# A change to a kernel

A Trainium2 kernel in Tile for eight cores. Each change is traced through the code before it is run; then its result is given, and at the end why.

## The inputs

From the reference program:

~~~python
kernel_name = 'mk_adaln_d1_jaxref_r8_393ffe'
~~~

The reference program's inputs, by name, type and shape, before any split over the cores:

~~~text
L0_attn_x: bfloat16 [8, 512, 128]
L0_attn_Wq: bfloat16 [4, 128, 128]
L0_attn_bq: bfloat16 [4, 128]
L0_attn_Wk: bfloat16 [4, 128, 128]
L0_attn_bk: bfloat16 [4, 128]
L0_attn_Wv: bfloat16 [4, 128, 128]
L0_attn_bv: bfloat16 [4, 128]
L0_attn_Wo: bfloat16 [4, 128, 128]
L0_attn_bo: bfloat16 [4, 128]
L0_attn_W1: bfloat16 [4, 128, 512]
L0_attn_b1: bfloat16 [4, 512]
L0_attn_W2: bfloat16 [4, 512, 128]
L0_attn_b2: bfloat16 [4, 128]
L0_attn_g1: bfloat16 [4, 128]
L0_attn_be1: bfloat16 [4, 128]
L0_attn_g2: bfloat16 [4, 128]
L0_attn_be2: bfloat16 [4, 128]
L0_attn_gf: bfloat16 [128]
L0_attn_bef: bfloat16 [128]
L0_ffn_router_w: bfloat16 [128, 16]
L0_ffn_router_b: bfloat16 [16]
L0_ffn_w_gate: bfloat16 [16, 128, 176]
L0_ffn_w_up: bfloat16 [16, 128, 176]
L0_ffn_w_down: bfloat16 [16, 176, 128]
L0_ffn_sw_gate: bfloat16 [128, 176]
L0_ffn_sw_up: bfloat16 [128, 176]
L0_ffn_sw_down: bfloat16 [176, 128]
L0_c: bfloat16 [8, 128]
L0_wmod: bfloat16 [128, 768]
~~~

## The kernel

This version passes the check below. Parts that the changes do not touch are left out, as marked.

~~~python
import numpy as np
import ml_dtypes
import concourse.bass as bass
import concourse.tile as tile
from concourse import mybir
BF = mybir.dt.bfloat16
F32 = mybir.dt.float32
FR = mybir.dt.float32r
ALU = mybir.AluOpType
AF = mybir.ActivationFunctionType
AX = mybir.AxisListType
L = 4
NE = 16
FF = 176
CAP = 640.0
LIFT = 0.0
TRIES = 1
DENSE_ = 0.0
ACT_SET = "natural_log_exp_and_others"
def input_shard_spec():
    ax = ("core_a", "core_b", "hbm")
    return {"L0_attn_x": (ax, None, None), "L0_c": (ax, None)}
class Buf:
    def __init__(self, make=None, tile=None, ready=0.0):
        self.make, self.t, self.ready = make, tile, ready
        self.writers, self.readers = [], []
        self.psum = False
    def __getitem__(self, k):
        return self.t[k]
class Op:
    __slots__ = ("eng", "cost", "fn", "deps", "users", "prio", "nleft", "ready", "end", "bufs", "table", "idx", "bias", "psum", "inner", "wc")
class Planner:
    LAT = 0.17
    SAME = {"PE": 0.0, "DVE": 0.07, "ACT": 0.06, "POOL": 0.06}
    SWITCH = 1.3
    SLACK, FILL, START, DENSE = 0.1, 0.27, 4.0, DENSE_
    def __init__(self, nbanks):
        self.ops, self.done = [], {}
        self.free = {"PE": 0.0, "DVE": 0.0, "ACT": 0.0, "POOL": 0.0}
        self.banks = [0.0] * nbanks
        self.table = None
        self.lift = 0.0
        self.filler = None
        self.cols = []
    def op(self, eng, cost, fn, r=(), w=(), pw=(), after=(), table=None, bias=0.0, wc=None):
        o = Op()
        o.eng, o.cost, o.fn, o.table, o.bias = eng, cost, fn, table, bias + self.lift
        deps = set(after)
        ready = 0.0
        for b in r:
            deps.update(b.writers)
            ready = max(ready, b.ready)
        for b in w:
            deps.update(b.writers)
            deps.update(b.readers)
        for b in r:
            b.readers.append(o)
        for b in list(w) + list(pw):
            b.writers.append(o)
        o.deps, o.ready = deps, ready
        o.wc = cost / 0.00053 if wc is None else wc
        o.bufs = list(dict.fromkeys(list(r) + list(w) + list(pw)))
        o.end = None
        o.idx = len(self.ops)
        self.ops.append(o)
        return o
    def _plan(self, ops, noise):
        nleft = [len(o.inner) for o in ops]
        ready = [o.ready for o in ops]
        end = [0.0] * len(ops)
        free = dict(self.free)
        banks = list(self.banks)
        table = self.table
# ... lines 74 to 83 left out
        order = []
        while len(order) < len(ops):
# ... lines 86 to 121 left out
            if e == "PE" and self.filler:
# ... lines 123 to 129 left out
                if st > self.START and sum(c for _, c in cols) < self.DENSE:
                    fill += 1
                    if st - t < self.FILL:
                        st = t + self.FILL
                    cols.append((st, 512))
                cols.append((st + o.cost, o.wc))
            end[i] = free[e] = st + o.cost
            order.append((i, fill))
            for b in o.bufs:
                left[b] -= 1
                if b.psum and left[b] == 0:
                    banks[bank[b]] = end[i] + self.LAT
            for u in o.users:
                nleft[u] -= 1
                ready[u] = max(ready[u], end[i] + (self.SAME[e] if ops[u].eng == e else self.LAT))
                if nleft[u] == 0:
                    avail[ops[u].eng].append(u)
        return max(end), order, bank, end, free, banks, table, cols
    def run(self, tries=1):
        ops, self.ops = self.ops, []
        pos = {o: i for i, o in enumerate(ops)}
        for o in ops:
            o.users = []
            o.psum = [b for b in o.bufs if b.psum]
        for o in ops:
            o.inner = [d for d in o.deps if d.end is None]
            for d in o.inner:
                d.users.append(pos[o])
            for d in o.deps:
                if d.end is not None:
                    o.ready = max(o.ready, d.end + (self.SAME[o.eng] if d.eng == o.eng else self.LAT))
        for o in reversed(ops):
            o.prio = o.cost + max([ops[u].prio + (self.SAME[o.eng] if ops[u].eng == o.eng else self.LAT) for u in o.users], default=0.0)
        rng = np.random.default_rng(1)
        best, noise = None, np.ones(len(ops))
        for t in range(tries):
            cur = noise if t == 0 else noise * np.exp(0.03 * rng.standard_normal(len(ops)) * (rng.random(len(ops)) < 0.3))
            r = self._plan(ops, cur)
            if r is not None and (best is None or r[0] <= best[0]):
                best, noise = r, cur
        assert best is not None, "no operation can run"
        _, order, bank, end, self.free, self.banks, self.table, self.cols = best
        for i, fill in order:
            o = ops[i]
            o.end = end[i]
            for _ in range(fill):
                self.filler()
            for b in o.bufs:
                if b.t is None and (b.make is not None):
                    b.t = b.make(bank[b]) if b.psum else b.make()
            o.fn()
        return best[0]
def _constants():
    p = np.arange(128)
    ident = np.eye(128)
# ... lines 185 to 200 left out
    return np.concatenate(cols, axis=1).astype(ml_dtypes.bfloat16), off
def kernel(tc, ins, outs):
    nc = tc.nc
    out = outs[0]
    V, S, T, G = nc.vector, nc.scalar, nc.tensor, nc.gpsimd
    pid = nc.sync.partition_id()
    I = {k.replace("L0_", ""): v for k, v in ins.items()}
    cnp, coff = _constants()
    cdram = nc.inline_tensor(cnp, name="consts")
    rm = (np.arange(8)[None, :] < np.arange(8)[:, None]).astype(np.float32)
    rdram = nc.inline_tensor(rm, name="rankmask")
    s3 = np.zeros((3, 512), np.float32)
    s3[0, :256] = 1.0
    s3[1, 256:] = 1.0
    s3[2, :] = 1.0
    sdram = nc.inline_tensor(s3.astype(ml_dtypes.bfloat16), name="halves")
    from contextlib import ExitStack
    with ExitStack() as es:
        P = lambda name, bufs, **k: es.enter_context(tc.tile_pool(name=name, bufs=bufs, **k))
        cp = P("const", 1)
        wp = P("work", 2)
        sp = P("small", 4)
        ps = P("psum", 1, space=bass.MemoryType.PSUM)
        pl = Planner(7)
        warm = cp.tile([128, 512], BF, name="warm")
        V.memset(warm[:], 1.0)
        sink = ps.tile([128, 512], F32, tag="sink", name="sink")
        pl.filler = lambda: T.matmul(sink[:], lhsT=warm[:, 0:128], rhs=warm[:], start=True, stop=True)
        op = pl.op
        A = lambda n, b=0: 0.09 + 0.00078 * n + (0.09 if b else 0)
        D = lambda n: 0.07 + 0.00104 * n
        Q = lambda n: 0.07 + 0.00052 * n
        M = lambda n: 0.00053 * n
        def psb(name, dt=F32, cols=512):
            b = Buf(make=lambda bank: ps.tile([128, cols], dt, tag="b%d" % bank, name=name))
            b.psum = True
            return b
        def wbuf(shape, dt, tag, bufs=2):
            return Buf(make=lambda: wp.tile(shape, dt, tag=tag, name=tag, bufs=bufs))
        def cbuf(shape, dt, name, ready=0.0):
            return Buf(tile=cp.tile(shape, dt, name=name), ready=ready)
# ... lines 242 to 247 left out
        CT = cbuf([128, cnp.shape[1]], BF, "consts_sb", 3.2)
        nc.sync.dma_start(out=CT[:], in_=cdram[:, :])
        sel3 = cbuf([3, 512], BF, "sel3", 4.0)
        b3 = cbuf([3, L * 128], BF, "b3", 4.5)
# ... lines 252 to 254 left out
        QN = ["attn_Wq", "attn_Wk", "attn_Wv", "attn_Wo"]
# ... lines 256 to 282 left out
        nc.sync.dma_start(out=rows[:, 0, :], in_=I["attn_g2"][L - 1:L, :].to_broadcast([128, 128]))
        nc.sync.dma_start(out=rows[:, 1, :], in_=I["attn_be2"][L - 1:L, :].to_broadcast([128, 128]))
        nc.sync.dma_start(out=rows[:, 2, :], in_=I["attn_gf"][:].unsqueeze(0).to_broadcast([128, 128]))
        nc.sync.dma_start(out=rows[:, 3, :], in_=I["attn_bef"][:].unsqueeze(0).to_broadcast([128, 128]))
        xN2 = cbuf([128, 2, 2, 128], BF, "xN2", 22.0)
        nc.sync.dma_start(out=xN2[:], in_=I["attn_x"][0, :, :].rearrange("(s p j) d -> p s j d", s=2, j=2))
        rw = cbuf([128, NE], BF, "rw", 22.0)
        rb = cbuf([1, NE], BF, "rb", 22.0)
        nc.sync.dma_start(out=rw[:], in_=I["ffn_router_w"][:, :])
        nc.sync.dma_start(out=rb[:], in_=I["ffn_router_b"][:].unsqueeze(0))
        rmask = cbuf([128, 8], F32, "rmask", 22.0)
        nc.sync.dma_start(out=rmask[:], in_=rdram[bass.ds(pid, 1), :].to_broadcast([128, 8]))
        gA = cbuf([128, 17, 128], BF, "gA", 40.0)
        uA = cbuf([128, 17, 128], BF, "uA", 40.0)
        gB = cbuf([128, 18, 64], BF, "gB", 40.0)
        uB = cbuf([128, 18, 64], BF, "uB", 40.0)
        dA = cbuf([128, 17, 128], BF, "dA", 40.0)
        dB = cbuf([128, 9, 128], BF, "dB", 40.0)
        C = lambda n: CT[:, coff[n][0]:coff[n][1]]
        ident, keep, neg, hm, kvm, upper, ones, lower = (C(n) for n in ("ident", "keep", "neg", "hm", "kvm", "upper", "ones", "lower"))
        keep8 = keep.unsqueeze(1).to_broadcast([128, 8, 64])
        neg8 = neg.unsqueeze(1).to_broadcast([128, 8, 64])
        mhalf = cbuf([128, 4], F32, "mhalf")
        V.memset(mhalf[:], -0.5)
# ... lines 307 to 310 left out
        hmf = cbuf([128, 4], F32, "hmf")
        op("POOL", 0.2, lambda: G.tensor_copy(out=hmf[:], in_=hm), [CT], [hmf])
        epr = cbuf([1, 32], F32, "epr")
        G.memset(epr[:], 1e-6)
# ... lines 315 to 317 left out
        for s in range(2):
            op("POOL", 0.6, lambda s=s: G.memset(V18[s][:], 0.0), [], [V18[s]], bias=-500.0)
            op("POOL", 0.2, lambda s=s: (G.memset(V18[s][0:64, :, :, 0, 8:9], 1.0), G.memset(V18[s][64:128, :, :, 1, 8:9], 1.0)), [], [V18[s]], bias=-500.0)
        V9 = []
        for s in range(2):
            V9.append([])
            for i in range(2):
                t = cbuf([128, 2, 16, 9], BF, "v9_%d%d" % (s, i))
                op("POOL", 0.35, lambda t=t: G.memset(t[:], 1.0), [], [t], bias=-500.0 - 100 * i)
                V9[s].append(t)
        def expert_zero():
            G.memset(gB[:, :, 48:64], 0.0)
            G.memset(gB[:, 17, 0:48], 0.0)
            G.memset(uB[:, :, 48:64], 0.0)
            G.memset(uB[:, 17, 0:48], 0.0)
            G.memset(dB[32:64, :, :], 0.0)
            G.memset(dB[96:128, :, :], 0.0)
            G.memset(dB[64:96, 8, :], 0.0)
        zero = op("POOL", 4.0, expert_zero, [], [gB, uB, dB], bias=-1000.0)
        zero.ready = 15.0
        def expert_loads():
            for (a, b, w, sw) in ((gA, gB, "ffn_w_gate", "ffn_sw_gate"), (uA, uB, "ffn_w_up", "ffn_sw_up")):
                nc.sync.dma_start(out=a[:, 0:16, :], in_=I[w][:, :, 0:128].rearrange("e d f -> d e f"))
                nc.sync.dma_start(out=b[:, 0:16, 0:48], in_=I[w][:, :, 128:176].rearrange("e d f -> d e f"))
                nc.sync.dma_start(out=a[:, 16, :], in_=I[sw][:, 0:128])
                nc.sync.dma_start(out=b[:, 16, 0:48], in_=I[sw][:, 128:176])
            nc.sync.dma_start(out=dA[:, 0:16, :], in_=I["ffn_w_down"][:, 0:128, :].rearrange("e f d -> f e d"))
            wdB = I["ffn_w_down"][:, 128:176, :].rearrange("(i two) f d -> two f i d", two=2)
            nc.sync.dma_start(out=dB[0:48, 0:8, :], in_=wdB[0])
            nc.sync.dma_start(out=dB[64:112, 0:8, :], in_=wdB[1])
            nc.sync.dma_start(out=dA[:, 16, :], in_=I["ffn_sw_down"][0:128, :])
            nc.sync.dma_start(out=dB[0:48, 8, :], in_=I["ffn_sw_down"][128:176, :])
        def stats(src, view, first=None):
            mk = lambda shape, tag: Buf(make=lambda: sp.tile(shape, F32, tag=tag, name=tag, bufs=10))
            st, mv, ve, rs = [mk([128, 6], "st") for _ in range(2)], mk([128, 2, 2], "mv"), mk([128, 2], "ve"), mk([128, 2], "rs")
            for j in range(2):
                op("DVE", 0.2, lambda j=j: V.bn_stats(out=st[j][:], in_=view(src)[:, j, :]), [src], [st[j]])
            for j in range(2):
                op("DVE", 0.075, lambda j=j: V.bn_aggr(out=mv[:, j, :], in_=st[j][:]), [st[j]], pw=[mv])
            op("DVE", 0.07, lambda: V.tensor_scalar(out=ve[:], in0=mv[:, :, 1], scalar1=1e-5, scalar2=None, op0=ALU.add), [mv], [ve])
            op("POOL", 0.67, lambda: G.tensor_tensor(out=rs[:], in0=ve[:], in1=mhalf[:, 0:2], op=ALU.pow), [ve], [rs])
            return mv, rs
        def ln_T(src, view, scale, shift, cb, name):
            mv, rs = stats(src, view)
            zt = psb("zt")
            for j in range(2):
                z = wbuf([128, 128], F32, "z", 8)
                op("DVE", 0.27, lambda j=j, z=z: V.tensor_scalar(out=z[:], in0=view(src)[:, j, :], scalar1=mv[:, j, 0:1], scalar2=rs[:, j:j + 1],
                                                            op0=ALU.subtract, op1=ALU.mult), [src, mv, rs], [z])
                op("PE", 0.14, lambda j=j, z=z: T.transpose(zt[:, 128 * j:128 * j + 128], z[:], idf[:]), [z, idf], [zt], wc=128)
            xT = wbuf([128, 256], FR, name, 4)
            op("ACT", A(256, 1), lambda: S.activation(out=xT[:], in_=zt[:, 0:256], func=AF.Identity, scale=scale(), bias=shift()), [zt, cb], [xT])
            return xT
# ... lines 371 to 374 left out
        op("DVE", 0.07, lambda: V.tensor_copy(out=cf[:, 0:1], in_=cT[:]), [cT], [cf])
        op("ACT", 0.1, lambda: S.activation(out=cf[:, 1:2], in_=cf[:, 0:1], func=AF.Tanh, scale=0.5), [cf], [cf])
        op("DVE", 0.07, lambda: V.scalar_tensor_tensor(out=cf[:, 2:3], in0=cf[:, 1:2], scalar=1.0, in1=cf[:, 0:1], op0=ALU.add, op1=ALU.mult), [cf], [cf])
        op("DVE", 0.14, lambda: V.tensor_scalar(out=sc[:], in0=cf[:, 2:3].to_broadcast([128, 128]), scalar1=0.5, scalar2=None, op0=ALU.mult), [cf], [sc])
        def mod_mm():
            for i in range(2):
                T.matmul(mcp[:, i:i + 1], lhsT=wmod[:, 128 * i:128 * i + 128], rhs=sc[:, 0:1], start=(i == 0), stop=(i == 1))
        op("PE", 0.1, mod_mm, [wmod, sc], [mcp])
        def mod_ev():
            V.tensor_copy(out=mcol[:, 0:1], in_=mcp[:, 0:1])
            V.tensor_scalar(out=mcol[:, 1:2], in0=mcp[:, 1:2], scalar1=1.0, scalar2=None, op0=ALU.add)
        op("DVE", 0.2, mod_ev, [mcp], [mcol])
        op("DVE", 0.14, lambda: V.tensor_copy(out=idf[:], in_=ident), [CT], [idf])
        op("DVE", 0.14, lambda: V.tensor_copy(out=idr[:], in_=ident), [CT], [idr])
        X = [ln_T(xN, lambda b, s=s: b[:, 2 * s:2 * s + 2, :], lambda: mcol[:, 1:2], lambda: mcol[:, 0:1], mcol, "xT%d" % s) for s in range(2)]
# ... lines 390 to 393 left out
        op("POOL", 0.6, lambda: G.tensor_copy(out=w1[0][:], in_=w1b0[:]), [w1b0], [w1[0]])
        for l in range(1, L):
            for i in range(4):
                op("POOL", 0.25, lambda i=i, l=l: G.tensor_copy(out=wqr[l][i][:], in_=wqbr[:, i, l - 1, :]), [wqbr], [wqr[l][i]], bias=-1000.0)
            op("POOL", 0.6, lambda l=l: G.tensor_copy(out=w1[l][:], in_=w1br[:, l - 1, :]), [w1br], [w1[l]], bias=-1000.0)
# ... lines 399 to 401 left out
        op("DVE", 0.12, lambda: V.tensor_copy(out=cols[:], in_=pv[:, 0:32]), [pv], [cols])
        col = lambda i, l: (lambda: cols[:, 4 * i + l:4 * i + l + 1])
        def v2(t):
            return t[:, 0:256].rearrange("p (j d) -> p j d", d=128)
        b1c = lambda l, f: cols[:, 16 + 4 * l + f:16 + 4 * l + f + 1]
        def qkv(l, s, prev, eload):
# ... lines 408 to 411 left out
            op("PE", M(512), lambda: T.matmul(pq[:], lhsT=b3[:, lw], rhs=sel3[:], start=True, stop=False), [b3, sel3], [pq], after=prev, wc=12)
            def mm():
                T.matmul(pq[:, 0:256], lhsT=wqr[l][0][:], rhs=xT[:], start=False, stop=False)
                T.matmul(pq[:, 256:512], lhsT=wqr[l][1][:], rhs=xT[:], start=False, stop=True)
# ... lines 416 to 423 left out
                op("DVE", D(256), lambda c=c: V.scalar_tensor_tensor(out=f[:, c], in0=e[:, c], scalar=1.0, in1=pq[:, c], op0=ALU.min, op1=ALU.max), [pq], [fb], pw=[f], after=[ee[-1]])
# ... lines 425 to 428 left out
            def mmv():
                T.matmul(pv_[:, 0:256], lhsT=ones[0:1, :], rhs=brow[0:1, 0, lw].unsqueeze(1).to_broadcast([1, 2, 128]), start=True, stop=False)
                for j in range(2):
                    T.matmul(pv_[:, 128 * j:128 * j + 128], lhsT=xT[:, 128 * j:128 * j + 128], rhs=wqr[l][2][:], start=False, stop=(j == 1))
# ... lines 433 to 440 left out
                op("POOL", 0.45, lambda i=i, rr=rr: G.tensor_copy(out=v18[rr, :, :, i, 0:8], in_=v9[rr, :, :, 0:8]), [v9], pw=[v18], after=prev18[s])
            qx = wbuf([128, 4, 256], BF, "qx%d" % s, 1)
            def mk(h):
                o, i, m = qx[:, h, :], f[:, 0:256], hm[:, h:h + 1]
                if h >= 2:
                    S.activation(out=o, in_=i, func=AF.Copy, scale=hmf[:, h:h + 1])
                else:
                    V.tensor_scalar(out=o, in0=i, scalar1=m, scalar2=None, op0=ALU.mult)
# ... lines 449 to 452 left out
            def tr():
                for j in range(2):
                    T.transpose(pk[:, 128 * j:128 * j + 128], f[:, 256 + 128 * j:256 + 128 * j + 128], ident)
# ... lines 456 to 460 left out
        def scores(s, d):
            Ss = []
            f, qx = d["f"], d["qx"]
            for g in range(4):
                pscore = psb("pscore")
                rg = slice(32 * g, 32 * g + 32)
                act = g >= 3
                def mm(pscore=pscore, rg=rg, act=act, g=g):
                    for jj in range(2):
                        for ab in range(2):
                            t0 = 128 * jj + 64 * ab
                            T.matmul(pscore[64 * ab:64 * ab + 64, 256 * jj:256 * jj + 256].rearrange("p (h t) -> p h t", h=4),
                                     lhsT=f[rg, 256 + t0:256 + t0 + 64], rhs=qx[rg, :, t0:t0 + 64],
                                     start=(jj == 0), stop=(not act and jj == 1), tile_position=(32 * g, 64 * ab),
                                     skip_group_check=True)
                    if act:
                        T.matmul(pscore[:], lhsT=ident, rhs=neg8, start=False, stop=True, skip_group_check=True)
# ... lines 478 to 483 left out
                    op("DVE", D(512), lambda Sg=Sg, pr=pr: V.tensor_tensor(out=Sg[:], in0=pr(), in1=keep8, op=ALU.mult), [pscore], [Sg])
# ... lines 485 to 501 left out
                def emit(part=part):
                    for n, (o, rr, m) in part:
                        d = D_[m // 2]
                        T.matmul(pstate[:, o:o + 144], lhsT=d["kN"][rr, m % 2, :], rhs=d["v9"][rr, m % 2, :, :].rearrange("p h e -> p (h e)"),
                                 start=(n == first), stop=(n == last), skip_group_check=True)
# ... lines 507 to 510 left out
            op("DVE", D(144 * (c1 - c0)), lambda: V.tensor_tensor(
                out=t[:], in0=pstate[:, 0:144 * (c1 - c0)].rearrange("p (c e) -> p c e", e=144),
                in1=kvm.unsqueeze(1).to_broadcast([128, c1 - c0, 144]), op=ALU.mult), [pstate], [t])
# ... lines 514 to 519 left out
            def eps():
                T.matmul(o9()[:, :, :, 8], lhsT=onr[:], rhs=epr[:], start=True, stop=False, skip_group_check=True)
            op("PE", 0.1, eps, [onr, epr], [po], after=Ss[0].writers, wc=0)
            def intra(g):
                for h in range(4 * g, 4 * g + 4):
                    for jj in range(2):
                        T.matmul(po[64 * jj:64 * jj + 64, 18 * h:18 * h + 18], lhsT=Ss[g][:, 4 * jj + h % 4, :],
                                 rhs=v18[:, jj, h, :, :].rearrange("p b e -> p (b e)"),
                                 start=False, stop=False, skip_group_check=True)
# ... lines 529 to 532 left out
            def inter():
                for ab in range(2):
                    for jj in range(2):
                        c = 4 * s + 2 * jj + ab
                        pj = slice(64 * jj, 64 * jj + 64)
                        t0 = 128 * jj + 64 * ab
                        if c:
                            t, i = stt[c]
                            T.matmul(o9()[pj, :, ab, :], lhsT=d["f"][:, t0:t0 + 64], rhs=t[:, i, :].rearrange("p (h e) -> p h e", e=9),
                                     start=False, stop=(ab == 1), skip_group_check=True)
# ... lines 543 to 548 left out
                op("DVE", 0.2, lambda ab=ab, at=at: V.tensor_tensor(out=at[:], in0=o9()[:, :, ab, 0:8],
                                                                    in1=den[:, :, ab].unsqueeze(2).to_broadcast([128, 16, 8]), op=ALU.mult), [po, den], [at])
# ... lines 551 to 554 left out
        def project(l, s, attT, d, den):
# ... lines 556 to 558 left out
            def res():
                T.matmul(pr_[:, 0:256], lhsT=ones[0:1, :], rhs=brow[0:1, 1, lw].unsqueeze(1).to_broadcast([1, 2, 128]), start=True, stop=False)
                for j in range(2):
                    jc = slice(128 * j, 128 * j + 128)
                    T.matmul(pr_[:, jc], lhsT=xT[:, jc], rhs=idr[:], start=False, stop=False)
            op("PE", 0.5, res, [xT, brow], [pr_], after=den.writers, wc=256)
            def mm():
                for j in range(2):
                    jc = slice(128 * j, 128 * j + 128)
                    T.matmul(pr_[:, jc], lhsT=attT[:, j, :, :].rearrange("p b q -> p (b q)"), rhs=wqr[l][3][:], start=False, stop=(j == 1))
# ... lines 569 to 571 left out
        def ffn(l, s, x1, den, gload):
# ... lines 573 to 578 left out
            py = psb("py")
            gts = [wbuf([128, 2, 256], BF, "gt%d%d" % (s, f)) for f in range(2)]
            for fp in range(2):
                def mm(fp=fp):
                    for i in range(2):
                        f = 2 * fp + i
                        T.matmul(phs[fp][:, 256 * i:256 * i + 256], lhsT=w1[l][:, 128 * f:128 * f + 128], rhs=x1[:], start=(i == 0), stop=(i == 1),
                                 skip_group_check=True)
                op("PE", M(512), mm, [x1, w1[l]], [phs[fp]])
            def res():
                T.matmul(py[:, 0:256], lhsT=ones[0:1, :], rhs=brow[0:1, 2, lw].unsqueeze(1).to_broadcast([1, 2, 128]), start=True, stop=False)
                for j in range(2):
                    T.matmul(py[:, 128 * j:128 * j + 128], lhsT=cut(x1, j), rhs=idr[:], start=False, stop=False)
# ... lines 592 to 597 left out
                def mm2(fp=fp):
                    for i in range(2):
                        for j in range(2):
                            T.matmul(py[:, 128 * j:128 * j + 128], lhsT=cut(gts[fp][:, i, :], j), rhs=w2[l][:, 2 * fp + i, :], start=False,
                                     stop=(fp == 1 and i == 1 and j == 1))
# ... lines 603 to 607 left out
        pys = None
        def both(fn):
            r = []
            for s in range(2):
                pl.lift = LIFT * (1 - s)
                r.append(fn(s))
            pl.lift = 0.0
            return r
        tdum = cbuf([1, 2], F32, "tdum")
        op("DVE", 0.05, lambda: V.memset(tdum[:], 0.0), [], [tdum])
        def preload(table, func, after):
            return op("ACT", 0.1, lambda: S.activation(out=tdum[:, 1:2], in_=tdum[:, 0:1], func=func), [tdum], after=after, table=table)
        for l in range(L):
# ... lines 621 to 623 left out
            SS = both(lambda s: scores(s, Dd[s]))
# ... lines 625 to 633 left out
            if l < L - 1:
                X = both(lambda s: ln_T(pys[s], v2, col(2, l), col(3, l), cols, "xT%d" % s))
# ... lines 636 to 641 left out
        for i, m in enumerate((0, 3)):
            ab = wbuf([128, 128], F32, "ab%d" % i, 1)
            sg = wbuf([128, 128], F32, "sg%d" % i, 1)
            op("ACT", 0.2, lambda ab=ab, m=m: S.activation(out=ab[:], in_=modr[:, m, :], func=AF.Abs), [modr], [ab])
            def fix(ab=ab, sg=sg, m=m, i=i):
                G.tensor_scalar(out=ab[:], in0=ab[:], scalar1=0.25, scalar2=2.0, op0=ALU.max, op1=ALU.mult)
                G.tensor_scalar(out=sg[:], in0=modr[:, m, :], scalar1=0.0, scalar2=-0.5, op0=ALU.is_ge, op1=ALU.add)
                G.tensor_tensor(out=gab[:, i, :], in0=ab[:], in1=sg[:], op=ALU.mult)
# ... lines 650 to 654 left out
        op("POOL", 0.4, lambda: G.tensor_tensor(out=gaA[:], in0=gab[:, 0, :], in1=rows[:, 2, :], op=ALU.mult), [gab, rows], [gaA])
        op("POOL", 0.4, lambda: G.tensor_tensor(out=gaB[:], in0=gab[:, 0, :], in1=rows[:, 3, :], op=ALU.mult), [gab, rows], [gaB])
        op("POOL", 1.1, lambda: G.tensor_tensor(out=xb[:], in0=xN2[:].rearrange("p s j d -> p (s j) d"),
                                                in1=gaB[:].unsqueeze(1).to_broadcast([128, 4, 128]), op=ALU.add), [xN2, gaB], [xb])
        op("POOL", 0.4, lambda: G.tensor_scalar(out=cb1[:], in0=modr[:, 2, :], scalar1=1.0, scalar2=None, op0=ALU.add), [modr], [cb1])
# ... lines 660 to 664 left out
        hhT = cbuf([128, 512], BF, "hhT")
        hlT = cbuf([128, 512], BF, "hlT")
        def ln_N(src, view, dst, scale, sbuf, shift, hbuf):
            mv, rs = stats(src, view)
            for j in range(2):
                t = wbuf([128, 128], F32, "z", 8)
                op("DVE", 0.21, lambda j=j, t=t: V.scalar_tensor_tensor(out=t[:], in0=view(src)[:, j, :], scalar=mv[:, j, 0:1], in1=scale(), op0=ALU.subtract, op1=ALU.mult), [src, mv, sbuf], [t])
                op("DVE", 0.21, lambda j=j, t=t: V.scalar_tensor_tensor(out=dst[:, j, :], in0=t[:], scalar=rs[:, j:j + 1], in1=shift(j), op0=ALU.mult, op1=ALU.add), [t, rs, hbuf], pw=[dst])
# ... lines 673 to 678 left out
            op("DVE", D(256), lambda s=s: V.tensor_tensor(out=hl[s][:], in0=h2[s][:], in1=hh[s][:], op=ALU.subtract), [h2[s], hh[s]], [hl[s]])
            for src, dst, e in ((hh[s], hhT, "ACT"), (hl[s], hlT, "DVE")):
                pt = psb("pt", BF, 512)
                def tr(pt=pt, src=src):
                    for j in range(2):
                        T.transpose(pt[:, 128 * j:128 * j + 128], src[:, j, :], ident)
# ... lines 685 to 688 left out
        def rmm():
            T.matmul(plg[:, 0:64], lhsT=ones[0:1, :], rhs=rb[0:1, :].unsqueeze(1).to_broadcast([1, 4, 16]), start=True, stop=False)
            for j in range(4):
                jc = slice(128 * j, 128 * j + 128)
                T.matmul(plg[:, 16 * j:16 * j + 16], lhsT=hhT[:, jc], rhs=rw[:], start=False, stop=False)
                T.matmul(plg[:, 16 * j:16 * j + 16], lhsT=hlT[:, jc], rhs=rw[:], start=False, stop=(j == 3))
        op("PE", 0.6, rmm, [hhT, hlT, rb, rw], [plg])
        mx = cbuf([128, 4, 8], F32, "mx")
        def mxs():
            for j in range(4):
                V.max(out=mx[:, j, :], in_=plg[:, 16 * j:16 * j + 16])
# ... lines 700 to 702 left out
        op("DVE", 0.15, lambda: V.tensor_tensor(out=selb[:], in0=lg4(), in1=mx[:, :, 1:2].to_broadcast([128, 4, 16]), op=ALU.is_ge), [plg, mx], [selb])
# ... lines 704 to 706 left out
        def cmm():
            T.matmul(pc3(0, 5), lhsT=upper, rhs=bc(0, 5), start=True, stop=False, skip_group_check=True)
            T.matmul(pc3(0, 2), lhsT=upper, rhs=bc(1, 2), start=False, stop=False, skip_group_check=True)
            T.matmul(pc3(2, 5), lhsT=lower, rhs=bc(0, 3), start=False, stop=False, skip_group_check=True)
            T.matmul(pc3(2, 5), lhsT=ones, rhs=bc(1, 3), start=False, stop=False, skip_group_check=True)
            for i in (2, 3):
                T.matmul(pc3(2, 4), lhsT=upper, rhs=bc(i, 2), start=False, stop=False, skip_group_check=True)
                T.matmul(pc3(4, 5), lhsT=ones, rhs=bc(i, 1), start=False, stop=False, skip_group_check=True)
            for i in (0, 2):
                T.matmul(pc3(i + 1, i + 2), lhsT=ident, rhs=bc(i, 1), start=False, stop=(i == 2), skip_group_check=True)
        op("PE", 0.9, cmm, [selb], [pc])
        cnt = cbuf([128, 5, 16], F32, "cnt")
        op("DVE", 0.15, lambda: V.tensor_copy(out=cnt[:], in_=pc3(0, 5)), [pc], [cnt])
        lg = cbuf([128, 4, 16], F32, "lg")
        op("DVE", 0.15, lambda: V.tensor_tensor(out=lg[:], in0=lg4(), in1=mx[:, :, 0:1].to_broadcast([128, 4, 16]), op=ALU.subtract), [plg, mx], [lg])
        ex = cbuf([128, 4, 16], F32, "ex")
        op("ACT", 0.15, lambda: S.activation(out=ex[:], in_=lg[:], func=AF.Exp), [lg], [ex], table="exp")
        wgt = cbuf([128, 4, 16], F32, "wgt")
        zs = cbuf([128, 3, 4], F32, "zs")
        def wts():
            V.tensor_tensor(out=wgt[:], in0=ex[:], in1=selb[:], op=ALU.mult)
            V.tensor_reduce(out=zs[:, 0, :], in_=ex[:], axis=AX.X, op=ALU.add)
            V.tensor_reduce(out=zs[:, 1, :], in_=wgt[:], axis=AX.X, op=ALU.add)
            V.scalar_tensor_tensor(out=zs[:, 2, :], in0=zs[:, 0, :], scalar=1e-9, in1=zs[:, 1, :], op0=ALU.mult, op1=ALU.add)
            V.reciprocal(out=zs[:, 2, :], in_=zs[:, 2, :])
            V.tensor_tensor(out=wgt[:], in0=wgt[:], in1=zs[:, 2, :].unsqueeze(2).to_broadcast([128, 4, 16]), op=ALU.mult)
        op("DVE", 1.0, wts, [ex, selb], [zs, wgt])
        ET = mybir.EngineType
        engs = {ET.PE, ET.DVE, ET.Activation, ET.Pool}
        with tc.manual_schedule(engines=engs):
            pl.run(TRIES)
        expert_loads()
        call = cbuf([128, 8, 16], F32, "call")
        with tc.collective(replica_groups=[list(range(8))], shared_outs=[call[:]], sems=1) as cc:
            (recv,) = cc.sems
            inc = cc.remote_dma_broadcast_einops(call[:], cnt[:, 4, :], remote_sem=recv, repeat="R p f -> S p R f")
            cc.wait_inc(recv, inc, acquire=[call[:]])
        call.ready = max(pl.free.values()) + 3.0
        cm = cbuf([128, 8, 16], F32, "cm")
        base = cbuf([128, 16], F32, "base")
        pos = cbuf([128, 4, 16], F32, "pos")
        wb = cbuf([128, 4, 16], BF, "wb")
        def poss():
            V.tensor_tensor(out=cm[:], in0=call[:], in1=rmask[:].unsqueeze(2).to_broadcast([128, 8, 16]), op=ALU.mult)
            V.tensor_reduce(out=base[:], in_=cm[:].rearrange("p r e -> p e r"), axis=AX.X, op=ALU.add)
            V.tensor_tensor(out=pos[:], in0=cnt[:, 0:4, :], in1=base[:].unsqueeze(1).to_broadcast([128, 4, 16]), op=ALU.add)
            V.scalar_tensor_tensor(out=wb[:], in0=pos[:], scalar=CAP, in1=wgt[:], op0=ALU.is_lt, op1=ALU.mult)
        op("DVE", 0.8, poss, [call, cnt, wgt], [cm, base, pos, wb])
        yT = psb("yT")
        ndown = [0]
        order = [16] + list(range(16))
        units = []
        sgs = {}
        def gate(key, lhsT):
            pg = psb("pg")
            sgt = cbuf([128, 512], BF, "sg_%s%d" % key)
            op("PE", M(512), lambda: T.matmul(pg[:], lhsT=lhsT(), rhs=hhT[:], start=True, stop=True), [hhT, gA, gB], [pg])
            op("ACT", A(512), lambda: S.activation(out=sgt[:], in_=pg[:], func=AF.Silu), [pg], [sgt], table="silu")
            sgs[key] = sgt
        total = 17 * 1 + 9
        def down(h, K, lhsT):
            def mm():
                T.matmul(yT[:], lhsT=lhsT(), rhs=h[0:K, :], start=(ndown[0] == 0), stop=(ndown[0] == total - 1), skip_group_check=True)
                ndown[0] += 1
            op("PE", M(512), mm, [h, dA, dB], [yT])
        def xw_of(e, pool):
            pw = psb("pw")
            def mm():
                for j in range(4):
                    T.matmul(pw[:, 128 * j:128 * j + 128], lhsT=wb[:, j, e:e + 1].to_broadcast([128, 128]), rhs=ident,
                             start=(j == 0), stop=(j == 3))
            op("PE", M(512), mm, [wb], [pw])
            xw = wbuf([128, 512], BF, "xw", 6)
            if pool:
                ws = wbuf([128, 512], BF, "ws", 4)
                op("ACT", A(512), lambda: S.copy(out=ws[:], in_=pw[:]), [pw], [ws])
                op("POOL", 1.1, lambda: G.tensor_tensor(out=xw[:], in0=ws[:], in1=hhT[:], op=ALU.mult), [ws, hhT], [xw])
            else:
                op("DVE", D(512), lambda: V.tensor_tensor(out=xw[:], in0=pw[:], in1=hhT[:], op=ALU.mult), [pw, hhT], [xw])
            return xw
        def up(K, mms, key, rd):
            pu = psb("pu")
            op("PE", M(512), lambda: [T.matmul(pu[a:b, :], lhsT=lt(), rhs=x[:], start=True, stop=True) for a, b, lt, x in mms], rd, [pu])
            h = wbuf([128, 512], BF, "h", 6)
            sgt = sgs[key]
            op("DVE", D(512), lambda: V.tensor_tensor(out=h[0:K, :], in0=pu[0:K, :], in1=sgt[0:K, :], op=ALU.mult), [pu, sgt], [h])
            return h
        for e in order:
            gate(("a", e), lambda e=e: gA[:, e, :])
            if e % 2 == 0:
                gate(("b", e // 2), lambda e=e: gB[:, e:e + 2, :].rearrange("p a f -> p (a f)"))
        for i in (8, 0, 1, 2, 3, 4, 5, 6, 7):
            ee = (2 * i, 2 * i + 1) if i < 8 else (16,)
            xws = [hhT if e == 16 else xw_of(e, e % 3 != 0) for e in ee]
            for e, xw in zip(ee, xws):
                h = up(128, [(0, 128, lambda e=e: uA[:, e, :], xw)], ("a", e), [uA, xw])
                down(h, 128, lambda e=e: dA[:, e, :])
            K = 64 * len(ee)
            h = up(K, [(64 * n, 64 * n + 64, lambda n=n, i=i: uB[:, 2 * i + n, :], xw) for n, xw in enumerate(xws)], ("b", i), [uB] + xws)
            down(h, K, lambda i=i, K=K: dB[0:K, i, :])
        gbc = cbuf([128, 1], F32, "gbc")
        pgb = psb("pgb")
        op("PE", 0.2, lambda: T.transpose(pgb[:, 0:128], gab[:, 1, :], idf[:]), [gab, idf], [pgb])
        op("ACT", 0.1, lambda: S.copy(out=gbc[:], in_=pgb[:, 0:1]), [pgb], [gbc])
        resT = cbuf([128, 512], F32, "resT")
        mine = cbuf([128, 512], BF, "mine")
        for s in range(2):
            res = cbuf([128, 2, 128], F32, "res%d" % s)
            g2 = lambda: gab[:, 1, :].unsqueeze(1).to_broadcast([128, 2, 128])
            def rs_(s=s, res=res):
                G.tensor_tensor(out=res[:], in0=h2[s][:], in1=g2(), op=ALU.mult)
                G.tensor_tensor(out=res[:], in0=res[:], in1=x2[s][:], op=ALU.add)
            op("POOL", 1.3, rs_, [h2[s], x2[s], gab], [res], bias=5.0)
            prs = psb("prs")
            def trs(s=s, res=res, prs=prs):
                for j in range(2):
                    T.transpose(prs[:, 128 * j:128 * j + 128], res[:, j, :], idf[:])
            op("PE", 0.4, trs, [res], [prs])
            op("ACT", A(256), lambda s=s, prs=prs: S.copy(out=resT[:, 256 * s:256 * s + 256], in_=prs[:, 0:256]), [prs], [resT])
        for s in range(2):
            sl = slice(256 * s, 256 * s + 256)
            oT = wbuf([128, 256], BF, "oT")
            op("DVE", D(256), lambda oT=oT, sl=sl: V.scalar_tensor_tensor(out=oT[:], in0=yT[:, sl], scalar=gbc[:], in1=resT[:, sl], op0=ALU.mult, op1=ALU.add), [yT, gbc, resT], [oT])
            pot = psb("pot", BF, 256)
            def tro(oT=oT, pot=pot):
                for j in range(2):
                    T.transpose(pot[:, 128 * j:128 * j + 128], oT[:, 128 * j:128 * j + 128], ident)
            op("PE", 0.2, tro, [oT], [pot])
            op("ACT", A(256), lambda pot=pot, sl=sl: S.copy(out=mine[:, sl], in_=pot[:]), [pot], [mine])
        with tc.manual_schedule(engines=engs):
            pl.run()
        every = cp.tile([128, 8, 512], BF, name="every")
        with tc.collective(replica_groups=[list(range(8))], shared_outs=[every[:]], sems=1) as cc:
            (recv,) = cc.sems
            inc = cc.remote_dma_broadcast_einops(every[:], mine[:], remote_sem=recv, repeat="R p f -> S p R f")
            cc.wait_inc(recv, inc, acquire=[every[:]])
        for r in range(8):
            eng = nc.sync if r % 2 else nc.scalar
            eng.dma_start(out=out[r, :, :].rearrange("(s p j) d -> p s (j d)", s=2, j=2),
                          in_=every[:, r, :].rearrange("p (s f) -> p s f", s=2))
~~~

## The check

Each version is built for the chip and then run in the instruction-level simulator with its race detector on. The run must end, and the outputs must be finite and agree with the reference within bounds. A version can fail by a data race, a semaphore race, a deadlock, NaN or inf, wrong values, a read of memory that it has not written, or a refusal by the build. The simulator fills memory that was never written with NaN and refuses most reads of bytes that still belong to an earlier tile. Tile gives a tile its slot at its first write; tiles of one tag take their slots in the order in which the code first writes them, while other ready work may be reordered; a deadlock over slots is found when the kernel is built. The race detector takes semaphore waits and drains, with what follows from them, as order. Queue order serves between TensorE's matmuls and transposes, except in the row-tile case below; on another engine it does not order a compute instruction's write after an earlier compute instruction's read, whatever the distance. It also counts as data races, when nothing orders them, two engines on one PSUM bank and 32-partition quadrant, reads included; two matmuls from different row tiles of one tiling mode into one bank and quadrant; and two Pool instructions in which different Q7 cores both read or both write the same 16 partitions, the cores being counted from each operand's start partition. A wait on an engine's compute instruction covers its earlier compute instructions. Most reads of SBUF or PSUM bytes last written under another tensor's name are refused, padding included.

## Change 1, to the kernel above

~~~diff
--- before.py
+++ after.py
@@ -28,22 +28,23 @@
     def __getitem__(self, k):
         return self.t[k]
 class Op:
-    __slots__ = ("eng", "cost", "fn", "deps", "users", "prio", "nleft", "ready", "end", "bufs", "table", "idx", "bias", "psum", "inner", "wc")
+    __slots__ = ("eng", "cost", "fn", "deps", "users", "prio", "nleft", "ready", "end", "bufs", "table", "idx", "bias", "psum", "inner", "wc", "lag")
 class Planner:
     LAT = 0.17
-    SAME = {"PE": 0.0, "DVE": 0.07, "ACT": 0.06, "POOL": 0.06}
+    SAME = {"PE": 0.0, "DVE": 0.07, "ACT": 0.06, "POOL": 0.06, "SP": 0.0}
     SWITCH = 1.3
     SLACK, FILL, START, DENSE = 0.1, 0.27, 4.0, DENSE_
     def __init__(self, nbanks):
         self.ops, self.done = [], {}
-        self.free = {"PE": 0.0, "DVE": 0.0, "ACT": 0.0, "POOL": 0.0}
+        self.free = {"PE": 0.0, "DVE": 0.0, "ACT": 0.0, "POOL": 0.0, "SP": 0.0}
         self.banks = [0.0] * nbanks
         self.table = None
         self.lift = 0.0
         self.filler = None
         self.cols = []
-    def op(self, eng, cost, fn, r=(), w=(), pw=(), after=(), table=None, bias=0.0, wc=None):
+    def op(self, eng, cost, fn, r=(), w=(), pw=(), after=(), table=None, bias=0.0, wc=None, lag=0.0):
         o = Op()
+        o.lag = lag
         o.eng, o.cost, o.fn, o.table, o.bias = eng, cost, fn, table, bias + self.lift
         deps = set(after)
         ready = 0.0
@@ -141,7 +142,7 @@
                     banks[bank[b]] = end[i] + self.LAT
             for u in o.users:
                 nleft[u] -= 1
-                ready[u] = max(ready[u], end[i] + (self.SAME[e] if ops[u].eng == e else self.LAT))
+                ready[u] = max(ready[u], end[i] + o.lag + (self.SAME[e] if ops[u].eng == e else self.LAT))
                 if nleft[u] == 0:
                     avail[ops[u].eng].append(u)
         return max(end), order, bank, end, free, banks, table, cols
@@ -159,7 +160,7 @@
                 if d.end is not None:
                     o.ready = max(o.ready, d.end + (self.SAME[o.eng] if d.eng == o.eng else self.LAT))
         for o in reversed(ops):
-            o.prio = o.cost + max([ops[u].prio + (self.SAME[o.eng] if ops[u].eng == o.eng else self.LAT) for u in o.users], default=0.0)
+            o.prio = o.cost + o.lag + max([ops[u].prio + (self.SAME[o.eng] if ops[u].eng == o.eng else self.LAT) for u in o.users], default=0.0)
         rng = np.random.default_rng(1)
         best, noise = None, np.ones(len(ops))
         for t in range(tries):
@@ -214,6 +215,7 @@
     s3[1, 256:] = 1.0
     s3[2, :] = 1.0
     sdram = nc.inline_tensor(s3.astype(ml_dtypes.bfloat16), name="halves")
+    seldram = nc.inline_tensor(np.repeat(np.eye(16), 48, axis=1).astype(ml_dtypes.bfloat16), name="slots")
     from contextlib import ExitStack
     with ExitStack() as es:
         P = lambda name, bufs, **k: es.enter_context(tc.tile_pool(name=name, bufs=bufs, **k))
@@ -294,10 +296,12 @@
         nc.sync.dma_start(out=rmask[:], in_=rdram[bass.ds(pid, 1), :].to_broadcast([128, 8]))
         gA = cbuf([128, 17, 128], BF, "gA", 40.0)
         uA = cbuf([128, 17, 128], BF, "uA", 40.0)
-        gB = cbuf([128, 18, 64], BF, "gB", 40.0)
-        uB = cbuf([128, 18, 64], BF, "uB", 40.0)
+        gB = cbuf([128, 816], BF, "gB", 40.0)
+        uB = cbuf([128, 816], BF, "uB", 40.0)
         dA = cbuf([128, 17, 128], BF, "dA", 40.0)
-        dB = cbuf([128, 9, 128], BF, "dB", 40.0)
+        dB = cbuf([128, 7, 128], BF, "dB", 40.0)
+        selB = cbuf([16, 768], BF, "selB", 40.0)
+        nc.sync.dma_start(out=selB[:], in_=seldram[:, :])
         C = lambda n: CT[:, coff[n][0]:coff[n][1]]
         ident, keep, neg, hm, kvm, upper, ones, lower = (C(n) for n in ("ident", "keep", "neg", "hm", "kvm", "upper", "ones", "lower"))
         keep8 = keep.unsqueeze(1).to_broadcast([128, 8, 64])
@@ -325,28 +329,24 @@
                 t = cbuf([128, 2, 16, 9], BF, "v9_%d%d" % (s, i))
                 op("POOL", 0.35, lambda t=t: G.memset(t[:], 1.0), [], [t], bias=-500.0 - 100 * i)
                 V9[s].append(t)
-        def expert_zero():
-            G.memset(gB[:, :, 48:64], 0.0)
-            G.memset(gB[:, 17, 0:48], 0.0)
-            G.memset(uB[:, :, 48:64], 0.0)
-            G.memset(uB[:, 17, 0:48], 0.0)
-            G.memset(dB[32:64, :, :], 0.0)
-            G.memset(dB[96:128, :, :], 0.0)
-            G.memset(dB[64:96, 8, :], 0.0)
-        zero = op("POOL", 4.0, expert_zero, [], [gB, uB, dB], bias=-1000.0)
-        zero.ready = 15.0
         def expert_loads():
             for (a, b, w, sw) in ((gA, gB, "ffn_w_gate", "ffn_sw_gate"), (uA, uB, "ffn_w_up", "ffn_sw_up")):
                 nc.sync.dma_start(out=a[:, 0:16, :], in_=I[w][:, :, 0:128].rearrange("e d f -> d e f"))
-                nc.sync.dma_start(out=b[:, 0:16, 0:48], in_=I[w][:, :, 128:176].rearrange("e d f -> d e f"))
+                nc.sync.dma_start(out=b[:, 0:768].rearrange("p (e f) -> p e f", f=48), in_=I[w][:, :, 128:176].rearrange("e d f -> d e f"))
                 nc.sync.dma_start(out=a[:, 16, :], in_=I[sw][:, 0:128])
-                nc.sync.dma_start(out=b[:, 16, 0:48], in_=I[sw][:, 128:176])
+                nc.sync.dma_start(out=b[:, 768:816], in_=I[sw][:, 128:176])
             nc.sync.dma_start(out=dA[:, 0:16, :], in_=I["ffn_w_down"][:, 0:128, :].rearrange("e f d -> f e d"))
-            wdB = I["ffn_w_down"][:, 128:176, :].rearrange("(i two) f d -> two f i d", two=2)
-            nc.sync.dma_start(out=dB[0:48, 0:8, :], in_=wdB[0])
-            nc.sync.dma_start(out=dB[64:112, 0:8, :], in_=wdB[1])
             nc.sync.dma_start(out=dA[:, 16, :], in_=I["ffn_sw_down"][0:128, :])
-            nc.sync.dma_start(out=dB[0:48, 8, :], in_=I["ffn_sw_down"][128:176, :])
+            nc.sync.dma_start(out=dB[0:48, 6, :], in_=I["ffn_sw_down"][128:176, :])
+            dB2 = dB[:, 0:6, :].rearrange("p (a g) d -> p a g d", a=2)
+            wd2 = I["ffn_w_down"][:, :, :].rearrange("(a e) f d -> e f a d", a=2)
+            for e in range(8):
+                f = 0
+                while f < 48:
+                    g, p = divmod(48 * e + f, 128)
+                    n = min(48 - f, 128 - p)
+                    nc.sync.dma_start(out=dB2[p:p + n, :, g, :], in_=wd2[e, 128 + f:128 + f + n, :, :])
+                    f += n
         def stats(src, view, first=None):
             mk = lambda shape, tag: Buf(make=lambda: sp.tile(shape, F32, tag=tag, name=tag, bufs=10))
             st, mv, ve, rs = [mk([128, 6], "st") for _ in range(2)], mk([128, 2, 2], "mv"), mk([128, 2], "ve"), mk([128, 2], "rs")
@@ -731,17 +731,14 @@
             V.reciprocal(out=zs[:, 2, :], in_=zs[:, 2, :])
             V.tensor_tensor(out=wgt[:], in0=wgt[:], in1=zs[:, 2, :].unsqueeze(2).to_broadcast([128, 4, 16]), op=ALU.mult)
         op("DVE", 1.0, wts, [ex, selb], [zs, wgt])
-        ET = mybir.EngineType
-        engs = {ET.PE, ET.DVE, ET.Activation, ET.Pool}
-        with tc.manual_schedule(engines=engs):
-            pl.run(TRIES)
         expert_loads()
         call = cbuf([128, 8, 16], F32, "call")
-        with tc.collective(replica_groups=[list(range(8))], shared_outs=[call[:]], sems=1) as cc:
-            (recv,) = cc.sems
-            inc = cc.remote_dma_broadcast_einops(call[:], cnt[:, 4, :], remote_sem=recv, repeat="R p f -> S p R f")
-            cc.wait_inc(recv, inc, acquire=[call[:]])
-        call.ready = max(pl.free.values()) + 3.0
+        def exchange():
+            with tc.collective(replica_groups=[list(range(8))], shared_outs=[call[:]], sems=1) as cc:
+                (recv,) = cc.sems
+                inc = cc.remote_dma_broadcast_einops(call[:], cnt[:, 4, :], remote_sem=recv, repeat="R p f -> S p R f")
+                cc.wait_inc(recv, inc, acquire=[call[:]])
+        op("POOL", 1.5, exchange, [cnt], [call])
         cm = cbuf([128, 8, 16], F32, "cm")
         base = cbuf([128, 16], F32, "base")
         pos = cbuf([128, 4, 16], F32, "pos")
@@ -751,59 +748,52 @@
             V.tensor_reduce(out=base[:], in_=cm[:].rearrange("p r e -> p e r"), axis=AX.X, op=ALU.add)
             V.tensor_tensor(out=pos[:], in0=cnt[:, 0:4, :], in1=base[:].unsqueeze(1).to_broadcast([128, 4, 16]), op=ALU.add)
             V.scalar_tensor_tensor(out=wb[:], in0=pos[:], scalar=CAP, in1=wgt[:], op0=ALU.is_lt, op1=ALU.mult)
-        op("DVE", 0.8, poss, [call, cnt, wgt], [cm, base, pos, wb])
+        op("DVE", 1.0, poss, [call, cnt, wgt], [cm, base, pos, wb])
+        pwt = psb("pwt", BF, 512)
+        wT = cbuf([16, 512], BF, "wT")
+        def trw():
+            for j in range(4):
+                T.transpose(pwt[0:16, 128 * j:128 * j + 128], wb[:, j, :], ident)
+        op("PE", 0.2, trw, [wb], [pwt])
+        op("DVE", 0.4, lambda: V.tensor_copy(out=wT[:], in_=pwt[0:16, :]), [pwt], [wT])
+        wbc = [wbuf([128, 512], BF, "S%d%d" % (s, g), 1) for s in range(2) for g in range(4)]
+        wbc += [wbuf([128, 512], BF, "gt%d%d" % (s, f)) for s in range(2) for f in range(2) for _ in range(2)]
+        hs = [wbuf([128, 512], BF, t, n) for t, n in (("xT0", 4), ("xT1", 4), ("x10", 4), ("x11", 4), ("f0", 2), ("f1", 2), ("attT0", 2), ("attT1", 2)) for _ in range(n)]
+        for e in range(16):
+            op("SP", 0.4, lambda e=e: nc.sync.dma_start(out=wbc[e][:], in_=wT[e:e + 1, :].unsqueeze(1).to_broadcast([1, 128, 512])), [wT], [wbc[e]], lag=2.0, bias=-e)
         yT = psb("yT")
-        ndown = [0]
-        order = [16] + list(range(16))
-        units = []
-        sgs = {}
-        def gate(key, lhsT):
+        ndown, hops = [0], []
+        total = 24
+        def unit(K, gate, up, dwn, weight, pool):
             pg = psb("pg")
-            sgt = cbuf([128, 512], BF, "sg_%s%d" % key)
-            op("PE", M(512), lambda: T.matmul(pg[:], lhsT=lhsT(), rhs=hhT[:], start=True, stop=True), [hhT, gA, gB], [pg])
-            op("ACT", A(512), lambda: S.activation(out=sgt[:], in_=pg[:], func=AF.Silu), [pg], [sgt], table="silu")
-            sgs[key] = sgt
-        total = 17 * 1 + 9
-        def down(h, K, lhsT):
+            sgt = wbuf([128, 512], BF, "sg", 6)
+            op("PE", M(512), lambda: T.matmul(pg[0:K, :], lhsT=gate(), rhs=hhT[:], start=True, stop=True), [hhT, gA, gB], [pg], bias=5.0, after=hops[-6:-5])
+            op("ACT", A(512), lambda: S.activation(out=sgt[0:K, :], in_=pg[0:K, :], func=AF.Silu), [pg], [sgt], table="silu", after=hops[-6:-5])
+            pu = psb("pu")
+            h = hs.pop()
+            op("PE", M(512), lambda: T.matmul(pu[0:K, :], lhsT=up(), rhs=hhT[:], start=True, stop=True), [hhT, uA, uB], [pu])
+            hops.append(op("DVE", D(512), lambda: V.tensor_tensor(out=h[0:K, :], in0=pu[0:K, :], in1=sgt[0:K, :], op=ALU.mult), [pu, sgt], [h]))
+            if isinstance(weight, int):
+                w = wbc[weight]
+                if pool:
+                    op("POOL", 1.1, lambda: G.tensor_tensor(out=h[:], in0=h[:], in1=w[:], op=ALU.mult), [w], [h])
+                else:
+                    op("DVE", 0.35, lambda: V.tensor_tensor(out=h[:], in0=h[:], in1=w[:], op=ALU.mult), [w], [h])
+            elif weight is not None:
+                pw = psb("pw")
+                op("PE", M(512), lambda: T.matmul(pw[:], lhsT=weight(), rhs=wT[:], start=True, stop=True), [wT, selB], [pw])
+                op("DVE", D(512), lambda: V.tensor_tensor(out=h[:], in0=pw[:], in1=h[:], op=ALU.mult), [pw], [h])
             def mm():
-                T.matmul(yT[:], lhsT=lhsT(), rhs=h[0:K, :], start=(ndown[0] == 0), stop=(ndown[0] == total - 1), skip_group_check=True)
+                T.matmul(yT[:], lhsT=dwn(), rhs=h[0:K, :], start=(ndown[0] == 0), stop=(ndown[0] == total - 1), skip_group_check=True)
                 ndown[0] += 1
             op("PE", M(512), mm, [h, dA, dB], [yT])
-        def xw_of(e, pool):
-            pw = psb("pw")
-            def mm():
-                for j in range(4):
-                    T.matmul(pw[:, 128 * j:128 * j + 128], lhsT=wb[:, j, e:e + 1].to_broadcast([128, 128]), rhs=ident,
-                             start=(j == 0), stop=(j == 3))
-            op("PE", M(512), mm, [wb], [pw])
-            xw = wbuf([128, 512], BF, "xw", 6)
-            if pool:
-                ws = wbuf([128, 512], BF, "ws", 4)
-                op("ACT", A(512), lambda: S.copy(out=ws[:], in_=pw[:]), [pw], [ws])
-                op("POOL", 1.1, lambda: G.tensor_tensor(out=xw[:], in0=ws[:], in1=hhT[:], op=ALU.mult), [ws, hhT], [xw])
-            else:
-                op("DVE", D(512), lambda: V.tensor_tensor(out=xw[:], in0=pw[:], in1=hhT[:], op=ALU.mult), [pw, hhT], [xw])
-            return xw
-        def up(K, mms, key, rd):
-            pu = psb("pu")
-            op("PE", M(512), lambda: [T.matmul(pu[a:b, :], lhsT=lt(), rhs=x[:], start=True, stop=True) for a, b, lt, x in mms], rd, [pu])
-            h = wbuf([128, 512], BF, "h", 6)
-            sgt = sgs[key]
-            op("DVE", D(512), lambda: V.tensor_tensor(out=h[0:K, :], in0=pu[0:K, :], in1=sgt[0:K, :], op=ALU.mult), [pu, sgt], [h])
-            return h
-        for e in order:
-            gate(("a", e), lambda e=e: gA[:, e, :])
-            if e % 2 == 0:
-                gate(("b", e // 2), lambda e=e: gB[:, e:e + 2, :].rearrange("p a f -> p (a f)"))
-        for i in (8, 0, 1, 2, 3, 4, 5, 6, 7):
-            ee = (2 * i, 2 * i + 1) if i < 8 else (16,)
-            xws = [hhT if e == 16 else xw_of(e, e % 3 != 0) for e in ee]
-            for e, xw in zip(ee, xws):
-                h = up(128, [(0, 128, lambda e=e: uA[:, e, :], xw)], ("a", e), [uA, xw])
-                down(h, 128, lambda e=e: dA[:, e, :])
-            K = 64 * len(ee)
-            h = up(K, [(64 * n, 64 * n + 64, lambda n=n, i=i: uB[:, 2 * i + n, :], xw) for n, xw in enumerate(xws)], ("b", i), [uB] + xws)
-            down(h, K, lambda i=i, K=K: dB[0:K, i, :])
+        unit(128, lambda: gA[:, 16, :], lambda: uA[:, 16, :], lambda: dA[:, 16, :], None, False)
+        unit(48, lambda: gB[:, 768:816], lambda: uB[:, 768:816], lambda: dB[0:48, 6, :], None, False)
+        for g in range(6):
+            c = slice(128 * g, 128 * g + 128)
+            unit(128, lambda c=c: gB[:, c], lambda c=c: uB[:, c], lambda g=g: dB[:, g, :], lambda c=c: selB[:, c], False)
+        for e in range(16):
+            unit(128, lambda e=e: gA[:, e, :], lambda e=e: uA[:, e, :], lambda e=e: dA[:, e, :], e, e % 3 == 1)
         gbc = cbuf([128, 1], F32, "gbc")
         pgb = psb("pgb")
         op("PE", 0.2, lambda: T.transpose(pgb[:, 0:128], gab[:, 1, :], idf[:]), [gab, idf], [pgb])
@@ -833,8 +823,9 @@
                     T.transpose(pot[:, 128 * j:128 * j + 128], oT[:, 128 * j:128 * j + 128], ident)
             op("PE", 0.2, tro, [oT], [pot])
             op("ACT", A(256), lambda pot=pot, sl=sl: S.copy(out=mine[:, sl], in_=pot[:]), [pot], [mine])
-        with tc.manual_schedule(engines=engs):
-            pl.run()
+        ET = mybir.EngineType
+        with tc.manual_schedule(engines={ET.PE, ET.DVE, ET.Activation, ET.Pool}):
+            pl.run(TRIES)
         every = cp.tile([128, 8, 512], BF, name="every")
         with tc.collective(replica_groups=[list(range(8))], shared_outs=[every[:]], sems=1) as cc:
             (recv,) = cc.sems
~~~

### Trace

1. The hunks, in order.
 - `Op`/`Planner`: a `lag` slot, and an "SP" entry in `SAME` and `free`; `lag` is added to user readiness and to priority.
 - `seldram`: a [16, 768] constant.
 - `gB`, `uB` become [128, 816], `dB` becomes [128, 7, 128]; `selB` [16, 768] is new, with a load.
 - `expert_zero` goes; `expert_loads` is repacked.
 - The first `pl.run` goes; the exchange becomes a POOL op.
 - `trw`, `pwt`, `wT` and sixteen SP broadcasts into `wbc` are new; `unit` replaces `gate`, `up`, `down` and `xw_of`.
 - One `pl.run(TRIES)` now covers everything.

2. Removed memsets: are unwritten bytes now read? `gB[:, 0:768]` is loaded from 16 experts of 48 columns, and `768:816` from the shared expert; 17·48 = 816, so every column has a writer. `uB` is the same. In `dB`, slice 6 is written only on partitions 0:48, and its reader is `dB[0:48, 6, :]` with `h[0:48]`. No other access reaches slice 6.

3. `dB` slices 0..5, by hand.
 - e=0: 48·0 gives g=0, p=0, n=48.
 - e=2: 96 gives g=0, p=96, n=min(48, 32)=32; then f=32 makes 128, so g=1, p=0, n=16.
 - e=5: 240 gives g=1, p=112, n=16; then g=2, p=0, n=32.
 - e=7: 336 gives g=2, p=80, n=48, ending at 128.
 With a=2, the upper half (experts 8..15) starts at flat row 384, which is slice 3. Both sides have shape [n, 2, 128]. Flat row 128g+p is therefore expert (128g+p)//48, matching column 128g+p of `gB`, and the one-hot `np.repeat(np.eye(16), 48, axis=1)`. All three orders agree.

4. Are the values kept? Formerly the weight scaled the input of the up product; now it scales h. The up product is linear and silu never saw the weight, so silu(g)·(w·u) equals w·(silu(g)·u) up to bf16 rounding. `pw` is `selB[:, c]`.T @ `wT`, with K=16, giving each row its expert's weight. `wT` is the transpose of `wb`, four [128, 16] blocks into `pwt[0:16]`, bf16 to bf16; 16 × 512 bf16 is 1 KiB of a 2 KiB bank. The shared units pass `None`, meaning weight one, as the old `hhT` path did.

5. Accumulation into `yT`: the units number 2 + 6 + 16 = 24 and `total = 24`. Could another down be emitted first and take `start`? `yT` is in `w`, so each down depends on all earlier writers and emission follows creation order. `ndown` is read at emission, 0 first and 23 last. K=48 against K=128: both begin at row 0, and no two row positions of one tiling mode meet there.

6. The h buffers: `hs` holds 4·4 + 2·4 = 24 Bufs, one per unit. `xT` is [128, 256] FR = 1024 bytes, and [128, 512] bf16 is 1024 too. `f` spans columns to 512 as lhsT and DVE output. `attT` and `x1` are created in left-out lines; Tile sizes a tag to its largest tile, so a smaller earlier use only grows the slot.

7. Can taking an old slot wait for ever? An h tile is made when its hop is emitted, and the hop reads `pu`, which came from `hhT`. `hhT` is written for both streams after the last layer, so readers of the last `xT`, `x1`, `f` and `attT` are its ancestors and already emitted on their engines. The slot's release thus never depends on a later instruction.

8. `wbc`: eight tags "S.." with one slot each, and four "gt" tags with two, the default of the visible `gts` line; 8 + 8 = 16. Their writer is the SP DMA after `wT`, hence after all attention work. Each `wbc[e]` has one reader, and these sixteen are the last tiles of their tags, so no later tile waits on them. The source `wT[e:e+1, :]` has one partition, then a zero step of 128, then 512 elements; the Trainium skill lets a DMA source repeat and takes the partition from dim 0. The destination names each element once. Element counts are 65536 on both sides; whether the differing rank is accepted is a builder matter, not shown.

9. The "sg" tag, six slots for 24 tiles. At unit k, `hops` has k entries; k=5 gives an empty slice, k=6 gives `hops[0]`, k=23 gives `hops[17]`. So silu k comes after hop k−6, the last reader of that tile. Within a residue class mod 6 only one tile is live when a silu is emitted, at most six in all.

10. Bank exhaustion: `pu` has no `after`, so could seven `pu` tiles block every `pg`? `pg` has bias 5 and early downs have the longest chain, so early units rank first; `pg` is freed by its silu, which carries the same gate. Bank choice is in `_plan`, left out, and cannot be settled further. The same holds for its use of "SP"; `free = dict(self.free)` carries the new key.

11. In-place products: `h = h·w` on DVE or Pool reads and writes identical elements from partition 0, in SBUF. Pool never touches PSUM. On Pool each core keeps its own 16 partitions. The hop-to-product order on DVE needs a semaphore; Tile sees the access to `h` and inserts it. The `pw` product has one PSUM input and one SBUF input, which is legal.

12. Exchange: `cnt` is read and `call` written, and `poss` lists `call` as a read, so it is emitted later. The waiting increment and `acquire=[call[:]]` are unchanged and keep their own `recv`. Any work Pool needs for `cnt` is an ancestor, so it precedes the wait on every core. Cores run one identical plan, so none waits for a peer that is held behind it. Whether `tc.collective` may sit inside `manual_schedule` is builder behaviour not printed; SP is outside the listed engines.

13. `expert_loads` now precedes the plan in the code. Its destinations have no earlier writer or reader, and their users get Tile's DMA waits. SBUF use falls: 26 KiB of `sg_` tiles and 16 KiB of xw/ws/h go, against 6 KiB of "sg" and about 2.5 KiB of `selB` and `wT`.

14. Weighing: no fault is certain on the printed lines. What remains is unseen: `_plan` banks and the collective inside the manual schedule. The riskiest new access is the SP broadcast into reused "S" and "gt" slots, closed by its dependence on `[wT]`, which follows every old reader. A pass is forecast, with a build refusal or deadlock as the residual.

Verdict before the run: it passes the check (chance of passing: 68 in 100).

### Result

The version passed the check.

## Why change 1 passed

A near version deadlocked:

~~~text
concourse.bass_interp.DeadlockException: Deadlock detected!
Tile sg_2158 (needed by I-2159, InstActivation from kernel.py::771) is waiting for a slot of tag 'sg' (without tag= or offset=, a tile's tag is its name) of pool 'work' (bufs=6); all of that tag's slots are held by sg_2111, sg_2118, sg_2134, sg_2136, sg_2140, sg_2152.
Tile pg_2164 (needed by I-2165, InstMatmult from kernel.py::770) is waiting for a slot of tag 'b3' of pool 'psum' (bufs=1); all of that tag's slots are held by pg_2121.
If the tiles on a line above must be live at the same time, raise bufs= for their tag or give some of them another tag.
[cut]
~~~

From that version to this one:

~~~diff
--- before.py
+++ after.py
@@ -761,17 +761,17 @@
         hs = [wbuf([128, 512], BF, t, n) for t, n in (("xT0", 4), ("xT1", 4), ("x10", 4), ("x11", 4), ("f0", 2), ("f1", 2), ("attT0", 2), ("attT1", 2)) for _ in range(n)]
         for e in range(16):
-            op("SP", 0.4, lambda e=e: nc.sync.dma_start(out=wbc[e][:], in_=wT[e:e + 1, :].to_broadcast([128, 512])), [wT], [wbc[e]], lag=2.0, bias=-e)
+            op("SP", 0.4, lambda e=e: nc.sync.dma_start(out=wbc[e][:], in_=wT[e:e + 1, :].unsqueeze(1).to_broadcast([1, 128, 512])), [wT], [wbc[e]], lag=2.0, bias=-e)
         yT = psb("yT")
-        ndown = [0]
+        ndown, hops = [0], []
         total = 24
         def unit(K, gate, up, dwn, weight, pool):
             pg = psb("pg")
             sgt = wbuf([128, 512], BF, "sg", 6)
-            op("PE", M(512), lambda: T.matmul(pg[0:K, :], lhsT=gate(), rhs=hhT[:], start=True, stop=True), [hhT, gA, gB], [pg], bias=5.0)
-            op("ACT", A(512), lambda: S.activation(out=sgt[0:K, :], in_=pg[0:K, :], func=AF.Silu), [pg], [sgt], table="silu")
+            op("PE", M(512), lambda: T.matmul(pg[0:K, :], lhsT=gate(), rhs=hhT[:], start=True, stop=True), [hhT, gA, gB], [pg], bias=5.0, after=hops[-6:-5])
+            op("ACT", A(512), lambda: S.activation(out=sgt[0:K, :], in_=pg[0:K, :], func=AF.Silu), [pg], [sgt], table="silu", after=hops[-6:-5])
             pu = psb("pu")
             h = hs.pop()
             op("PE", M(512), lambda: T.matmul(pu[0:K, :], lhsT=up(), rhs=hhT[:], start=True, stop=True), [hhT, uA, uB], [pu])
-            op("DVE", D(512), lambda: V.tensor_tensor(out=h[0:K, :], in0=pu[0:K, :], in1=sgt[0:K, :], op=ALU.mult), [pu, sgt], [h])
+            hops.append(op("DVE", D(512), lambda: V.tensor_tensor(out=h[0:K, :], in0=pu[0:K, :], in1=sgt[0:K, :], op=ALU.mult), [pu, sgt], [h]))
             if isinstance(weight, int):
                 w = wbc[weight]
~~~

The easiest place to break is the shared tag in `wbuf([128, 512], BF, "sg", 6)`: 24 units draw on six slots, and the first write of each tile is its silu. A slot returns only after the product reading that `sgt`. If the plan emits a seventh silu before the product that frees a slot, ACT waits; the gate results it should read stay in PSUM, so PE gate matmuls can stall on banks and the up matmuls behind them never feed those products.

The near version's message shows this state: the InstActivation at I-2159 wants a slot of 'sg' with all six held, and the InstMatmult at I-2165 wants 'b3', held by `pg_2121`. That ups queued behind I-2165 close the cycle is likely, as the message is cut.

`after=hops[-6:-5]` on gate and silu keeps it right; the other difference, the form of the SP broadcast's source, touches no tile of 'sg' or 'b3'. With k entries in `hops` the slice is empty to k=5, is `hops[0]` at k=6 and `hops[17]` at k=23, so silu k is planned after product k−6, the last reader of the tile six places earlier. At most six `sgt` tiles are then open in the plan, and in the plan a gate does not take a bank before the product that its silu waits for. The rule, from the check's statement of Tile and the message, is that a tile takes its slot at its first write and a slot cycle is found at build.

On a chip. No chip run of this version is shown, and a pass in the simulator leaves that open.

The trace in hindsight. The forecast was right. Step 9 decided it: it took the slice at k=5, 6 and 23 correctly and tied silu k to the last reader of tile k−6. Step 12 is loose in "so it precedes the wait on every core": by default `cc.wait_inc` executes nothing and holds no engine; later accesses of `call`, such as those in `poss`, wait for the count. Its conclusion stands. The other counts recompute. The pass settles the doubts left by steps 8 and 12, the broadcast's differing rank and the collective inside `manual_schedule`, for the builder and simulator. Step 10 rested on the left-out `_plan` for banks; the pass shows only that this plan found a workable order. Step 14 named the SP broadcast as riskiest, while the near version broke on 'sg'.

To carry over. When a planner reorders units that share a tag with few slots, check that the first write of tile k is made to follow the last reader of the tile `bufs` places earlier, and that the producer of its PSUM input carries the same dependence.
